# A change to a kernel

A Trainium2 kernel in Tile for eight cores. Each change is traced through the code before it is run; then its result is given, and at the end why.

## The inputs

From the reference program:

~~~python
kernel_name = 'mk_xattn_ffn_d2_seqx_r8_1f18a5'
~~~

The reference program's inputs, by name, type and shape, before any split over the cores:

~~~text
x: bfloat16 [8, 128, 128]
ctx_768: bfloat16 [8, 128, 96]
L0_xattn_Wq: bfloat16 [128, 128]
L0_xattn_bq: bfloat16 [128]
L0_xattn_Wkv: bfloat16 [256, 96]
L0_xattn_bkv: bfloat16 [256]
L0_xattn_Wo: bfloat16 [128, 128]
L0_xattn_bo: bfloat16 [128]
L0_ffn_router_w: bfloat16 [8, 128]
L0_ffn_expert_fc: bfloat16 [8, 128, 512]
L0_ffn_expert_proj: bfloat16 [8, 128, 512]
L1_xattn_Wq: bfloat16 [128, 128]
L1_xattn_bq: bfloat16 [128]
L1_xattn_Wk: bfloat16 [96, 128]
L1_xattn_bk: bfloat16 [128]
L1_xattn_Wv: bfloat16 [96, 128]
L1_xattn_bv: bfloat16 [128]
L1_xattn_Wo: bfloat16 [128, 128]
L1_xattn_bo: bfloat16 [128]
L1_ffn_Wg: bfloat16 [128, 8]
L1_ffn_bg: bfloat16 [8]
L1_ffn_W1: bfloat16 [8, 128, 256]
L1_ffn_b1: bfloat16 [8, 256]
L1_ffn_W2: bfloat16 [8, 256, 128]
L1_ffn_b2: bfloat16 [8, 128]
~~~

## The kernel

This version passes the check below.

~~~python
import math
import concourse.tile as tile
from concourse import bass, mybir
BF = mybir.dt.bfloat16
F32 = mybir.dt.float32
U32 = mybir.dt.uint32
I32 = mybir.dt.int32
ALU = mybir.AluOpType
ACT = mybir.ActivationFunctionType
AX = mybir.AxisListType
ENG = mybir.EngineType
SCALE = 1.0 / math.sqrt(8.0)
CLAMP = 10000.0
THRESH = 4224
Z_MIN, Z_MAX = 1e-20, 1e25
def input_shard_spec():
    b = ("core_a", "core_b", "hbm")
    return {"x": (b, None, None), "ctx_768": (b, None, None)}
def kernel(tc, ins, outs):
    nc = tc.nc
    out = outs[0]
    pe, dve, act, pool = nc.tensor, nc.vector, nc.scalar, nc.gpsimd
    mm = pe.matmul
    with (
        tc.sbuf_pool(name="sb", bufs=1) as sb,
        tc.sbuf_pool(name="wk", bufs=2) as wk,
        tc.psum_pool(name="pbig", bufs=4) as pbig,
        tc.psum_pool(name="psm", bufs=2) as psm,
        tc.psum_pool(name="pacc", bufs=2) as pacc,
        tc.manual_schedule(engines={ENG.PE, ENG.DVE, ENG.Activation, ENG.Pool, ENG.SP}),
    ):
        def T(shape, dt, name):
            return sb.tile(shape, dt, name=name)
        def small(shape, dt, name):
            return psm.tile(shape, dt, name=name, tag="small")
        def bank(shape, name):
            return pbig.tile(shape, F32, name=name, tag="big")
        ident = T([128, 128], BF, "ident")
        ones = T([128, 512], BF, "ones")
        eps = T([128, 1], F32, "eps")
        iota8 = T([128, 8], F32, "iota8")
        v1 = [T([128, 16, 9], BF, f"v1_{i}") for i in range(2)]
        wkp = [T([97, 4, 136], BF, f"wkp{i}") for i in range(2)]
        bkv = T([97, 256], BF, "bkv")
        wv0 = T([97, 16, 8], BF, "wv0")
        ctxT = T([97, 128], BF, "ctxT")
        e8 = T([128, 8, 128], BF, "e8")
        xs = T([128, 128], BF, "xs")
        ctx = T([128, 96], BF, "ctx")
        wkv = T([128, 2, 96], BF, "wkv")
        wq0 = T([128, 128], BF, "wq0")
        wo0 = T([128, 128], BF, "wo0")
        rw = T([8, 128], BF, "rw")
        fc = T([128, 8, 512], BF, "fc")
        proj = T([128, 8, 512], BF, "proj")
        wq1 = T([128, 128], BF, "wq1")
        wk1 = T([97, 128], BF, "wk1")
        wv1 = T([97, 128], BF, "wv1")
        wo1 = T([128, 128], BF, "wo1")
        wg = T([128, 8], BF, "wg")
        w1 = T([128, 8, 256], BF, "w1")
        w2 = T([128, 8, 2, 128], BF, "w2")
        b1 = T([128, 256], BF, "b1")
        row = T([128, 520], BF, "row")
        ROW = {}
        off = 0
        for n, w in (("L0_xattn_bq", 128), ("L0_xattn_bo", 128),
                     ("L1_xattn_bq", 128), ("L1_xattn_bo", 128), ("L1_ffn_bg", 8)):
            ROW[n] = row[:, off:off + w]
            off += w
        def ldrow(n, dst=None):
            src = ins[n][:] if len(ins[n].shape) == 1 else ins[n][:].flatten()
            nc.sync.dma_start(out=ROW[n][0:1] if dst is None else dst, in_=src.unsqueeze(0))
        dve.memset(ones[:, 0:128], 1.0)
        dve.memset(row[:], 0.0)
        nc.sync.dma_start(out=xs[:], in_=ins["x"][0])
        pool.memset(ident[:], 1.0)
        pool.affine_select(out=ident[:], in_=ident[:], compare_op=ALU.is_equal, fill=0.0, base=0,
                           pattern=[[-1, 128]], channel_multiplier=1)
        pool.memset(b1[:], 0.0)
        b2 = T([128, 128], BF, "b2")
        pool.memset(b2[:], 0.0)
        mask4 = T([128, 4], BF, "mask4")
        pool.memset(mask4[:], 0.0)
        for p in range(4):
            pool.memset(mask4[32 * p:32 * p + 32, p:p + 1], 1.0)
        act.dma_start(out=ctx[:], in_=ins["ctx_768"][0])
        nc.sync.dma_start(out=wkv[:], in_=ins["L0_xattn_Wkv"].rearrange("(a p) c -> p a c", p=128))
        nc.sync.dma_start(out=wq0[:], in_=ins["L0_xattn_Wq"][:, :])
        ldrow("L0_xattn_bkv", bkv[96:97, :])
        act.preload_act_table_set("natural_log_exp_and_others")
        ldrow("L0_xattn_bq")
        nc.sync.dma_start(out=wo0[:], in_=ins["L0_xattn_Wo"][:, :])
        ldrow("L0_xattn_bo")
        nc.sync.dma_start(out=rw[:], in_=ins["L0_ffn_router_w"][:, :])
        nc.sync.dma_start(out=wk1[0:96, :], in_=ins["L1_xattn_Wk"][:, :])
        ldrow("L1_xattn_bk", wk1[96:97, :])
        nc.sync.dma_start(out=wv1[0:96, :], in_=ins["L1_xattn_Wv"][:, :])
        ldrow("L1_xattn_bv", wv1[96:97, :])
        nc.sync.dma_start(out=wq1[:], in_=ins["L1_xattn_Wq"][:, :])
        ldrow("L1_xattn_bq")
        ldrow("L1_xattn_bo")
        nc.sync.dma_start(out=wo1[:], in_=ins["L1_xattn_Wo"][:, :])
        nc.sync.dma_start(out=wg[:], in_=ins["L1_ffn_Wg"][:, :])
        ldrow("L1_ffn_bg")
        nc.sync.dma_start(out=b1[0:8, :], in_=ins["L1_ffn_b1"][:, :])
        nc.sync.dma_start(out=b2[0:8, :], in_=ins["L1_ffn_b2"][:, :])
        dve.memset(eps[:], 1e-5)
        dve.memset(wkp[0][:], 0.0)
        dve.memset(ctxT[96:97, :], 1.0)
        for i in range(2):
            dve.memset(v1[i][:, :, 8:9], 1.0)
        center = T([128, 128], BF, "center")
        dve.tensor_scalar(out=center[:], in0=ident[:], scalar1=-1.0 / 128, scalar2=None, op0=ALU.add)
        pool.memset(wkp[1][:], 0.0)
        pool.memset(ones[:, 128:512], 1.0)
        for e in range(0, 8, 2):
            pool.dma_start(out=proj[:, e:e + 2], in_=ins["L0_ffn_expert_proj"][e:e + 2].rearrange("e d h -> d e h"))
        for e in range(0, 8, 2):
            pool.dma_start(out=fc[:, e:e + 2], in_=ins["L0_ffn_expert_fc"][e:e + 2].rearrange("e d h -> d e h"))
        def lhs_pad(t, v):
            f = t.rearrange("c v k -> c (v k)")
            return f[:, 128 * v:128 * v + 128]
        fast = [True]
        spare = [None]
        def warm(n):
            if fast[0] and n > 0:
                if spare[0] is None:
                    spare[0] = pacc.tile([128, 512], F32, name="acc", tag="acc")
                for _ in range(n):
                    mm(spare[0][:, 0:128], lhsT=ones[:, 0:128], rhs=ones[:, 0:128], start=True, stop=True)
        def take():
            t = spare[0]
            spare[0] = None
            return pacc.tile([128, 512], F32, name="acc", tag="acc") if t is None else t
        def transpose_ps(src, rows, cols, name="tp"):
            ps = small([cols, rows], BF, name)
            pe.transpose(ps[:], src, ident[:rows, :rows])
            return ps
        def copy(eng, out_, in_):
            if eng is act:
                act.copy(out=out_, in_=in_)
            else:
                eng.tensor_copy(out=out_, in_=in_)
        def transpose(src, rows, cols, name, eng=dve):
            ps = transpose_ps(src, rows, cols)
            dst = T([cols, rows], BF, name)
            copy(eng, dst[:], ps[:])
            return dst
        def moments(src):
            st = wk.tile([128, 6], F32, name="st", tag="st")
            dve.bn_stats(out=st[:], in_=src)
            mv = wk.tile([128, 2], F32, name="mv", tag="mv")
            dve.bn_aggr(out=mv[:], in_=st[:])
            return mv
        def log_var(mv):
            lg = wk.tile([128, 1], F32, name="lg", tag="lg")
            act.activation(lg[:], mv[:, 1:2], ACT.Ln, bias=eps[:])
            return lg
        def power(lg, exponent):
            rs = wk.tile([128, 1], F32, name="rs", tag="rs")
            act.activation(rs[:], lg[:], ACT.Exp, scale=exponent)
            return rs
        def stats(src):
            mv = moments(src)
            return mv, power(log_var(mv), -0.5)
        def normal(src, mv, rs, name):
            xn = T([128, 128], BF, "xn" + name)
            dve.tensor_scalar(out=xn[:], in0=src, scalar1=mv[:, 0:1], scalar2=rs[:], op0=ALU.subtract, op1=ALU.mult)
            return xn
        def normalize(src, mv, rs, name):
            return transpose(normal(src, mv, rs, name)[:], 128, 128, "xT" + name)
        def keys(i):
            kps = bank([128, 4, 128], "kps")
            for v in range(4):
                mm(kps[:, v], lhsT=lhs_pad(wkp[i][:], v), rhs=ctxT[:], start=True, stop=True)
            k = T([128, 4, 128], BF, f"kexp{i}")
            act.copy(out=k[:].rearrange("r v m -> r (v m)"), in_=kps[:].rearrange("r v m -> r (v m)"))
            return k
        def values(i, w, eng, pl=None):
            vps = pl.tile([128, 16, 8], F32, name="vps", tag="big") if pl else small([128, 16, 8], F32, "vps")
            mm(vps[:], lhsT=ctxT[:], rhs=w, start=True, stop=True)
            copy(eng, v1[i][:, :, 0:8], vps[:])
        def query_bias(bq):
            qps = small([128, 128], F32, "qps")
            mm(qps[:], lhsT=bq, rhs=ones[:, 0:128], start=True, stop=False)
            return qps
        warm(21)
        mv, rs = stats(xs[:])
        copy(dve, ctxT[0:96, :], transpose_ps(ctx[:], 128, 96)[:])
        warm(3)
        ps = pbig.tile([96, 2, 128], BF, name="tp2", tag="big")
        for a in range(2):
            pe.transpose(ps[:, a], wkv[:, a], ident[:])
        wkvh = ps[:].rearrange("c a (h k j) -> c (a h) k j", h=8, k=2)
        bkvh = bkv[96:97, :].rearrange("o (h k j) -> o h k j", h=16, k=2)
        def pad_dst(t):
            return t.rearrange("c v (q k) -> c v q k", k=8)[:, :, 0:16:4, :]
        act.copy(out=pad_dst(wkp[0][0:96]), in_=wkvh[:, :, 0, :].rearrange("c (p v) j -> c v p j", v=4))
        act.copy(out=wv0[0:96], in_=wkvh[:, :, 1, :])
        xn = normal(xs[:], mv, rs, "0")
        dve.tensor_copy(out=pad_dst(wkp[0][96:97]), in_=bkvh[:, :, 0, :].rearrange("o (p v) j -> o v p j", v=4))
        warm(1)
        wq0T = transpose(wq0[:], 128, 128, "wq0T")
        warm(1)
        xT = transpose(xn[:], 128, 128, "xT0")
        dve.tensor_copy(out=wv0[96:97], in_=bkvh[:, :, 1, :])
        kexp0 = keys(0)
        qps = query_bias(ROW["L0_xattn_bq"])
        projT = T([128, 8, 4, 128], BF, "projT")
        def proj_task(e, eng, big=False):
            t = []
            def f():
                t.append(pbig.tile([128, 4, 128], BF, name="tppb", tag="big") if big else small([128, 4, 128], BF, "tpp"))
                for c in range(4):
                    pe.transpose(t[0][:, c], proj[:, e, c * 128:(c + 1) * 128], ident[:])
            def g():
                copy(eng, projT[:, e].rearrange("h c d -> h (c d)"), t[0][:].rearrange("h c d -> h (c d)"))
            return f, g
        recs = T([128, 2, 16], F32, "recs")
        m80 = T([128, 8], F32, "m80")
        m8 = T([128, 8], F32, "m81")
        def query(qps, xT, wqT):
            mm(qps[:], lhsT=wqT, rhs=xT[:], start=False, stop=True)
            q = wk.tile([128, 128], BF, name="q", tag="q")
            dve.tensor_copy(out=q[:], in_=qps[:])
            return q
        def mix(O, rec):
            dve.reciprocal(out=rec, in_=O[:, :, 8])
            On = wk.tile([128, 16, 8], BF, name="On", tag="On")
            dve.tensor_tensor(out=On[:], in0=O[:, :, 0:8], in1=rec.unsqueeze(2).to_broadcast([128, 16, 8]), op=ALU.mult)
            return On
        def attention(i, q, kexp, v, hook, fill, SB=None, xT=None):
            O = take()[:, 0:144].rearrange("q (h j) -> q h j", j=9)
            S = []
            for p in range(4):
                if SB:
                    S.append(SB[p] if p < 2 else bias_s(p))
                    for j in range(4):
                        mm(S[p][:, j], lhsT=fold[:, p, j], rhs=xT[:], start=False, stop=j == 3, skip_group_check=True)
                    continue
                S.append(bank([128, 4, 128], "S"))
                r = slice(32 * p, 32 * p + 32)
                for j in range(4):
                    mm(S[p][:, j], lhsT=kexp[r, j, :], rhs=q[r, :], start=True, stop=True)
            PT = []
            for p in range(4):
                pt = wk.tile([128, 512], BF, name="PT", tag="PT", bufs=4)
                act.activation(pt[:], S[p][:].rearrange("k v q -> k (v q)"), ACT.Exp, scale=SCALE)
                PT.append(pt)
            for p in range(4):
                if p < 3 or i:
                    hook(p)
                warm(fill[p])
                av(O, PT[p], v, p)
            if not i:
                hook(3)
            return mix(O, recs[:, i])
        def attention_max(q, kexp, v, clamp):
            O = take()[:, 0:144].rearrange("q (h j) -> q h j", j=9)
            for p in range(4):
                S = bank([128, 4, 128], "S")
                r = slice(32 * p, 32 * p + 32)
                for j in range(4):
                    mm(S[:, j], lhsT=q[r, :], rhs=kexp[r, j, :], start=True, stop=True)
                sc = wk.tile([128, 4, 128], F32, name="sc", tag="sc")
                dve.tensor_scalar(out=sc[:], in0=S[:], scalar1=SCALE, scalar2=None, op0=ALU.mult)
                if clamp:
                    dve.tensor_scalar(out=sc[:], in0=sc[:], scalar1=clamp, scalar2=-clamp, op0=ALU.min, op1=ALU.max)
                mx = wk.tile([128, 4], F32, name="mx", tag="mx")
                dve.tensor_reduce(out=mx[:], in_=sc[:], axis=AX.X, op=ALU.max)
                dve.tensor_tensor(out=sc[:], in0=sc[:], in1=mx[:].unsqueeze(2).to_broadcast([128, 4, 128]), op=ALU.subtract)
                P = wk.tile([128, 4, 128], BF, name="P", tag="P")
                act.activation(P[:].rearrange("q v k -> q (v k)"), sc[:].rearrange("q v k -> q (v k)"), ACT.Exp)
                ps = small([128, 4, 128], BF, "tpp")
                for j in range(4):
                    pe.transpose(ps[:, j], P[:, j], ident[:])
                pt = wk.tile([128, 512], BF, name="PT", tag="PT", bufs=4)
                dve.tensor_copy(out=pt[:], in_=ps[:].rearrange("k v q -> k (v q)"))
                av(O, pt, v, p)
            rec = wk.tile([128, 16], F32, name="rec", tag="rec")
            return mix(O, rec[:])
        def av(O, pt, v, p):
            for i in range(4):
                mm(O[:, 4 * p + i, :], lhsT=pt[:, i * 128:(i + 1) * 128], rhs=v[:, 4 * p + i, :], start=True, stop=True)
        def out0_start():
            x1 = take()[:, 0:128]
            mm(x1, lhsT=ident[:], rhs=xs[:], start=True, stop=False)
            mm(x1, lhsT=ones[:, 0:128], rhs=ROW["L0_xattn_bo"], start=False, stop=False)
            xc = small([128, 128], F32, "xc")
            mm(xc[:], lhsT=center[:], rhs=xsT, start=True, stop=False)
            mm(xc[:], lhsT=boc[:], rhs=ones[:, 0:128], start=False, stop=False)
            return x1, xc
        def out0_end(On, x1, xc, after0, after1):
            oT = transpose(On[:].rearrange("q h j -> q (h j)"), 128, 128, "oT0")
            after0()
            mm(xc[:], lhsT=woc, rhs=oT[:], start=False, stop=True)
            mm(x1, lhsT=oT[:], rhs=wo0T, start=False, stop=True)
            after1()
            xT = T([128, 128], BF, "xT1")
            dve.tensor_copy(out=xT[:], in_=xc[:])
            return xT, x1
        def ffn0(xT, x1, tail=()):
            i80 = T([128, 8], U32, "i80")
            i80f = T([128, 1], F32, "i80f")
            oh = T([128, 8], BF, "oh")
            ohs = T([128, 4], F32, "ohs")
            xe = T([128, 4, 128], BF, "xe")
            def up0(e):
                h = bank([128, 4, 128], "h")
                for c in range(4):
                    mm(h[:, c], lhsT=fc[:, e, c * 128:(c + 1) * 128], rhs=xT[:] if e < 4 else xe[:, e - 4], start=True, stop=True)
                return h
            lps = small([128, 8], F32, "lps")
            mm(lps[:], lhsT=xT[:], rhs=rwT, start=True, stop=True)
            hs = {e: up0(e) for e in range(3)}
            st = wk.tile([128, 6], F32, name="st", tag="st")
            dve.bn_stats(out=st[:], in_=x1)
            dve.max(out=m80[:], in_=lps[:])
            mv = wk.tile([128, 2], F32, name="mv", tag="mv")
            dve.bn_aggr(out=mv[:], in_=st[:])
            if fast[0]:
                dve.tensor_scalar(out=oh[:], in0=lps[:], scalar1=m80[:, 0:1], scalar2=None, op0=ALU.is_ge)
            else:
                dve.max_index(out=i80[:], in_max=m80[:], in_values=lps[:])
                dve.tensor_copy(out=i80f[:], in_=i80[:, 0:1])
                dve.tensor_scalar(out=oh[:], in0=iota8[:], scalar1=i80f[:], scalar2=None, op0=ALU.is_equal)
            x1c = wk.tile([128, 128], F32, name="nacc", tag="xacc", bufs=4)
            dve.tensor_copy(out=x1c[:], in_=x1)
            mk = small([128, 4, 128], F32, "mask")
            for e in range(4):
                mm(mk[:, e], lhsT=oh[:, e + 4:e + 5].to_broadcast([128, 128]), rhs=ident[:], start=True, stop=True)
            hs[3] = up0(3)
            sq = {}
            rl = {}
            o2 = {}
            def relu0(e, eng=act):
                r = wk.tile([128, 512], BF, name="r", tag="r", bufs=6)
                h = hs[e][:].rearrange("h c t -> h (c t)")
                if eng is act:
                    act.activation(r[:], h, ACT.Relu)
                else:
                    eng.tensor_scalar(out=r[:], in0=h, scalar1=0.0, scalar2=None, op0=ALU.max)
                rl[e] = r
            def sq0(e, eng):
                s = wk.tile([128, 512], BF, name="s", tag="s", bufs=6)
                if eng is act:
                    act.activation(s[:], rl[e][:], ACT.Square)
                else:
                    eng.tensor_tensor(out=s[:], in0=rl[e][:], in1=rl[e][:], op=ALU.mult)
                sq[e] = s
            om = []
            def down0(e):
                if e < 4:
                    o2[e] = take() if e == 3 else small([128, 128], F32, "o2s")
                elif not om:
                    om.append(take())
                o = o2[e][:, 0:128] if e < 4 else om[0][:, 0:128]
                for c in range(4):
                    mm(o, lhsT=sq[e][:, c * 128:(c + 1) * 128], rhs=projT[:, e, c],
                       start=c == 0 and e <= 4, stop=c == 3 and (e < 4 or e == 7))
            acc = [x1c[:]]
            def comb0(e):
                n = wk.tile([128, 128], F32, name="nacc", tag="xacc", bufs=4)
                o, g = (o2[e][:, 0:128], ohs[:, e:e + 1]) if e < 4 else (om[0][:, 0:128], rs2[:])
                dve.scalar_tensor_tensor(out=n[:], in0=o, scalar=g, in1=acc[0], op0=ALU.mult, op1=ALU.add)
                acc[0] = n[:]
            def mask0(a):
                dve.tensor_tensor(out=xe[:, a:a + 2], in0=mk[:, a:a + 2], in1=xT[:].unsqueeze(1).to_broadcast([128, 2, 128]), op=ALU.mult)
            relu0(0)
            lg = log_var(mv)
            relu0(1, dve)
            sq0(0, pool)
            relu0(2)
            rs2 = power(lg, -1.0)
            sq0(1, pool)
            mask0(0)
            mask0(2)
            relu0(3)
            dve.tensor_scalar(out=ohs[:], in0=oh[:, 0:4], scalar1=rs2[:], scalar2=None, op0=ALU.mult)
            hs[4] = up0(4)
            sq0(2, dve)
            relu0(4)
            hs[5] = up0(5)
            down0(0)
            hs[6] = up0(6)
            relu0(5)
            sq0(3, dve)
            comb0(0)
            sq0(4, dve)
            down0(2)
            hs[7] = up0(7)
            relu0(6)
            comb0(2)
            down0(3)
            relu0(7)
            sq0(7, act)
            sq0(5, dve)
            down0(1)
            comb0(3)
            down0(4)
            sq0(6, dve)
            down0(5)
            comb0(1)
            if tail:
                tail[0]()
            down0(6)
            down0(7)
            if tail:
                tail[1]()
            comb0(7)
            return acc[0]
        mine = T([128, 128], BF, "mine")
        def bias1(k):
            h = bank([128, 2, 2, 128], "h1")
            for c in range(2):
                mm(h[:, c], lhsT=b1[:, c::2], rhs=e8[:, 2 * k:2 * k + 2, :], start=c == 0, stop=False, skip_group_check=True)
            return h
        def ffn1(On, x2h, x2l, hb, check=None):
            y = take()[:, 0:128]
            if check:
                check[0]()
            mm(y, lhsT=ones[:, 0:128], rhs=ROW["L1_xattn_bo"], start=True, stop=False)
            mm(y, lhsT=ident[:], rhs=x2h[:], start=False, stop=False)
            mm(y, lhsT=ident[:], rhs=x2l[:], start=False, stop=False)
            hb.append(bias1(2))
            o2 = []
            def bias2(e, n, o):
                o = o[:, 0:128 * n]
                for j in range(n):
                    mm(o[:, 128 * j:128 * j + 128], lhsT=e8[:, e + j], rhs=b2[:], start=j == 0, stop=False, skip_group_check=True)
                o2.extend(o[:, 128 * j:128 * j + 128] for j in range(n))
            oT = transpose(On[:].rearrange("q h j -> q (h j)"), 128, 128, "oT1")
            warm(2)
            hb.append(bias1(3))
            mm(y, lhsT=oT[:], rhs=wo1[:], start=False, stop=True)
            mv = moments(y)
            rs = power(log_var(mv), -0.5)
            x3 = T([128, 128], F32, "x3")
            dve.tensor_copy(out=x3[:], in_=y)
            act.preload_act_table(ACT.Gelu)
            if check:
                check[1]()
            lps = small([128, 8], F32, "lps")
            mm(lps[:], lhsT=ones[:, 0:128], rhs=bgp[0][:], start=True, stop=False)
            mm(lps[:], lhsT=ones[:, 0:128], rhs=bgp[1][:], start=False, stop=False)
            warm(18)
            if check:
                check[2]()
            xT = normalize(x3[:], mv, rs, "3")
            b01 = take()
            b23 = take()
            bias2(0, 1, b01)
            lpa = b01[:, 128:136]
            mm(lpa, lhsT=ones[:, 0:128], rhs=bgp[0][:], start=False, stop=False, skip_group_check=True)
            mm(lpa, lhsT=ones[:, 0:128], rhs=bgp[1][:], start=False, stop=False, skip_group_check=True)
            def up1(k):
                for j in range(2):
                    for c in range(2):
                        mm(hb[k][:, c, j], lhsT=w1[:, 2 * k + j, c::2], rhs=xT[:], start=False, stop=c == 1 and j == 1, skip_group_check=True)
            mm(lps[:], lhsT=xT[:], rhs=wgp[0][:], start=False, stop=False)
            mm(lps[:], lhsT=xT[:], rhs=wgp[1][:], start=False, stop=True)
            mm(lpa, lhsT=xT[:], rhs=wgp[0][:], start=False, stop=False, skip_group_check=True)
            mm(lpa, lhsT=xT[:], rhs=wgp[1][:], start=False, stop=True, skip_group_check=True)
            up1(0)
            bias2(1, 1, small([128, 128], F32, "o2s"))
            up1(1)
            bias2(2, 2, b23)
            up1(2)
            i8 = T([128, 8], U32, "i81")
            i8f = T([128, 2], F32, "i8f")
            th = T([128, 8], F32, "th")
            mk = T([128, 8], F32, "mk")
            mk2 = T([128, 8], F32, "mk2")
            rt = T([128, 8], F32, "rt")
            ge = T([128, 8], F32, "ge")
            zz = T([128, 1], F32, "zz")
            sm = T([128, 1], F32, "sm")
            dn = T([128, 1], F32, "dn")
            gl = {}
            def gelu(k, j=None):
                if k not in gl:
                    gl[k] = wk.tile([128, 2, 2, 128], BF, name="gl", tag="gl", bufs=4)
                if j is None:
                    act.activation(gl[k][:].rearrange("h a b t -> h (a b t)"), hb[k][:].rearrange("h a b t -> h (a b t)"), ACT.Gelu)
                else:
                    act.activation(gl[k][:, :, j], hb[k][:, :, j], ACT.Gelu)
            dve.max(out=m8[:], in_=lps[:])
            dve.max_index(out=i8[:], in_max=m8[:], in_values=lps[:])
            act.activation(th[:], lpa, ACT.Tanh, scale=-1.0, bias=m8[:, 0:1])
            gelu(0, 0)
            gelu(0, 1)
            dve.tensor_copy(out=i8f[:], in_=i8[:, 0:2])
            dve.tensor_scalar(out=th[:], in0=th[:], scalar1=1.0, scalar2=None, op0=ALU.add)
            dve.tensor_scalar(out=mk[:], in0=iota8[:], scalar1=i8f[:, 0:1], scalar2=None, op0=ALU.is_equal)
            dve.reciprocal(out=rt[:], in_=th[:])
            dve.scalar_tensor_tensor(out=mk2[:], in0=iota8[:], scalar=i8f[:, 1:2], in1=mk[:], op0=ALU.is_equal, op1=ALU.add)
            dve.scalar_tensor_tensor(out=ge[:], in0=rt[:], scalar=0.5, in1=mk2[:], op0=ALU.subtract, op1=ALU.mult, accum_out=sm[:])
            r4 = T([128, 4], F32, "r4")
            pool.tensor_tensor(out=r4[:], in0=rt[:, 0:4], in1=rt[:, 4:8], op=ALU.add)
            pool.tensor_tensor(out=r4[:, 0:2], in0=r4[:, 0:2], in1=r4[:, 2:4], op=ALU.add)
            pool.tensor_tensor(out=zz[:], in0=r4[:, 0:1], in1=r4[:, 1:2], op=ALU.add)
            pool.tensor_scalar(out=zz[:], in0=zz[:], scalar1=1e-9, scalar2=-4e-9, op0=ALU.mult, op1=ALU.add)
            pool.tensor_tensor(out=zz[:], in0=zz[:], in1=sm[:], op=ALU.add)
            acc_ = {}
            def down1(e):
                for c in range(2):
                    mm(o2[e], lhsT=gl[e // 2][:, c, e % 2], rhs=w2[:, e, c], start=False, stop=c == 1, skip_group_check=True)
            def comb1(e):
                n = wk.tile([128, 128], F32, name="nacc", tag=f"yacc{e % 2}", bufs=2)
                if e > 1:
                    dve.scalar_tensor_tensor(out=n[:], in0=o2[e], scalar=ge[:, e:e + 1], in1=acc_[e % 2][:], op0=ALU.mult, op1=ALU.add)
                else:
                    dve.tensor_scalar(out=n[:], in0=o2[e], scalar1=ge[:, e:e + 1], scalar2=None, op0=ALU.mult)
                acc_[e % 2] = n
            down1(0)
            bias2(4, 2, bank([128, 512], "o2b"))
            down1(1)
            up1(3)
            comb1(0)
            comb1(1)
            gelu(1)
            down1(2)
            down1(3)
            bias2(6, 2, bank([128, 512], "o2b"))
            comb1(2)
            comb1(3)
            dve.reciprocal(out=dn[:], in_=zz[:])
            for k in (2, 3):
                gelu(k)
                down1(2 * k)
                down1(2 * k + 1)
                comb1(2 * k)
                comb1(2 * k + 1)
            xa = T([128, 128], F32, "xa")
            dve.scalar_tensor_tensor(out=xa[:], in0=acc_[0][:], scalar=dn[:], in1=x3[:], op0=ALU.mult, op1=ALU.add)
            dve.scalar_tensor_tensor(out=mine[:], in0=acc_[1][:], scalar=dn[:], in1=xa[:], op0=ALU.mult, op1=ALU.add)
        def split(x):
            hi = T([128, 128], BF, "hi")
            lo = T([128, 128], BF, "lo")
            pool.tensor_copy(out=hi[:], in_=x)
            pool.tensor_tensor(out=lo[:], in0=x, in1=hi[:], op=ALU.subtract)
            return hi, lo
        pt = [proj_task(e, act if e in (3, 5, 6, 7) else dve, e > 2) for e in range(8)]
        boc = T([128, 128], BF, "boc")
        bs = T([128, 1], F32, "bs")
        pool.iota(iota8[:], pattern=[[1, 8]], base=0, channel_multiplier=0, allow_small_or_imprecise_dtypes=True)
        pool.tensor_copy(out=pad_dst(wkp[1][:]), in_=wk1[:].rearrange("c (p v j) -> c v p j", p=4, v=4))
        prep = T([128, 392], BF, "prep")
        wo0T, woc, xsT, rwT = prep[:, 0:128], prep[:, 128:256], prep[:, 256:384], prep[:, 384:392]
        wgp = [T([128, 8], BF, f"wgp{i}") for i in range(2)]
        bgp = [T([128, 8], BF, f"bgp{i}") for i in range(2)]
        for w, parts, n in ((wg[:], wgp, "w"), (ROW["L1_ffn_bg"], bgp, "b")):
            f = T([128, 8], F32, "tenth" + n)
            pool.tensor_scalar(out=f[:], in0=w, scalar1=0.1, scalar2=None, op0=ALU.mult)
            pool.tensor_copy(out=parts[0][:], in_=f[:])
            pool.tensor_tensor(out=parts[1][:], in0=f[:], in1=parts[0][:], op=ALU.subtract)
        q = query(qps, xT, wq0T[:])
        dve.tensor_reduce(out=bs[:], in_=ROW["L0_xattn_bo"], axis=AX.X, op=ALU.add)
        dve.tensor_scalar(out=bs[:], in0=bs[:], scalar1=-1.0 / 128, scalar2=None, op0=ALU.mult)
        dve.tensor_scalar(out=boc[:], in0=ROW["L0_xattn_bo"], scalar1=bs[:], scalar2=None, op0=ALU.add)
        values(0, wv0[:].rearrange("c h j -> c (h j)"), act)
        def hook0(p):
            if p == 0:
                pt[0][0]()
                pt[0][1]()
                ps = small([128, 392], F32, "prep")
                mm(ps[:, 256:384], lhsT=xs[:], rhs=ident[:], start=True, stop=True)
                mm(ps[:, 0:128], lhsT=wo0[:], rhs=ident[:], start=True, stop=True)
                mm(ps[:, 128:256], lhsT=wo0[:], rhs=center[:], start=True, stop=True)
                mm(ps[:, 384:392], lhsT=rw[:], rhs=ident[0:8, 0:8], start=True, stop=True)
                dve.tensor_copy(out=prep[:], in_=ps[:])
            elif p < 3:
                pt[p][0]()
                pt[p][1]()
            else:
                pt[3][0]()
                pt[4][0]()
        wqb = T([128, 128], BF, "wqb")
        bqm = T([128, 4], BF, "bqm")
        fold = T([128, 4, 4, 128], BF, "fold")
        fps = {}
        def fold_mm(p):
            fps[p] = bank([128, 4, 128], "fold")
            r = slice(32 * p, 32 * p + 32)
            mm(fps[p][:], lhsT=wqb[r, :], rhs=kv1[0][r], start=True, stop=True)
        def fold_copy(p):
            act.copy(out=fold[:, p], in_=fps[p][:])
        def bias_s(p):
            S = bank([128, 4, 128], "S")
            for j in range(4):
                mm(S[:, j], lhsT=kexp1[:, j, :], rhs=bqm[:, p:p + 1].to_broadcast([128, 128]), start=j == 0, stop=False, skip_group_check=True)
            return S
        On = attention(0, q, kexp0, v1[0], hook0, (2, 1, 1, 0))
        pt[3][1]()
        pt[4][1]()
        pt[5][0]()
        pt[5][1]()
        x1, xc = out0_start()
        def after0():
            wps = bank([128, 129], "wqb")
            mm(wps[:, 0:128], lhsT=wq1[:], rhs=ident[:], start=True, stop=True)
            mm(wps[:, 128:129], lhsT=ROW["L1_xattn_bq"], rhs=ones[:, 0:1], start=True, stop=True)
            dve.tensor_copy(out=wqb[:], in_=wps[:, 0:128])
            dve.tensor_scalar(out=bqm[:], in0=mask4[:], scalar1=wps[:, 128:129], scalar2=None, op0=ALU.mult)
            pt[6][0]()
            pt[6][1]()
        def after1():
            pt[7][0]()
            pt[7][1]()
        xT, x1 = out0_end(On, x1, xc, after0, after1)
        kv1 = []
        def tail0():
            kv1.append(keys(1))
        def tail1():
            for p in range(4):
                fold_mm(p)
            fold_copy(0)
        x2 = ffn0(xT, x1, (tail0, tail1))
        kexp1 = kv1[0]
        pool.dma_start(out=w1[:], in_=ins["L1_ffn_W1"].rearrange("e d h -> d e h"))
        x2h, x2l = split(x2)
        pool.tensor_copy(out=e8[:], in_=ident[:, 0:8].unsqueeze(2).to_broadcast([128, 8, 128]))
        pool.dma_start(out=w2[:], in_=ins["L1_ffn_W2"].rearrange("e (h c) d -> h e c d", c=2))
        mv = moments(x2)
        lg = log_var(mv)
        values(1, wv1[:], dve)
        rs = power(lg, -0.5)
        for p in (1, 2, 3):
            fold_copy(p)
        warm(13)
        SB = [bias_s(0)]
        warm(4)
        xT = normalize(x2, mv, rs, "2")
        SB.append(bias_s(1))
        hb = []
        def hook1(p):
            if p in (1, 2):
                hb.append(bias1(p - 1))
        On = attention(1, None, kexp1, v1[1], hook1, (0, 0, 0, 0), SB, xT)
        okc = T([128, 1], I32, "okc")
        below = T([128, 32], F32, "below")
        above = T([128, 32], F32, "above")
        good = T([128, 33], BF, "good")
        okp = []
        def check_rows():
            r = recs[:].rearrange("q l h -> q (l h)")
            pool.tensor_scalar(out=below[:], in0=r, scalar1=1.0 / Z_MIN, scalar2=None, op0=ALU.is_lt)
            pool.tensor_scalar(out=above[:], in0=r, scalar1=1.0 / Z_MAX, scalar2=None, op0=ALU.is_gt)
            pool.tensor_tensor(out=good[:, 0:32], in0=above[:], in1=below[:], op=ALU.mult)
            pool.tensor_scalar(out=good[:, 32:33], in0=m80[:, 0:1], scalar1=m80[:, 1:2], scalar2=None, op0=ALU.is_gt)
        def check_sum():
            okp.append(small([1, 33], F32, "okp"))
            mm(okp[0][:], lhsT=ones[:, 0:1], rhs=good[:], start=True, stop=True)
        def check_count():
            with nc.allow_low_precision("a count up to 4224"):
                dve.tensor_reduce(out=okc[0:1, :], in_=okp[0][:], axis=AX.X, op=ALU.add)
        ffn1(On, x2h, x2l, hb, check=(check_rows, check_sum, check_count))
        nok = nc.values_load(okc[0:1, 0:1], engines=[ENG.PE, ENG.DVE, ENG.Activation, ENG.Pool, ENG.SP], min_val=0, max_val=4224)
        with tc.If(nok < THRESH, preferred_fallthrough_block=False):
            fast[0] = False
            act.preload_act_table_set("natural_log_exp_and_others")
            mv, rs = stats(xs[:])
            xT = normalize(xs[:], mv, rs, "s0")
            On = attention_max(query(query_bias(ROW["L0_xattn_bq"]), xT, wq0T[:]), kexp0, v1[0], None)
            x1, xc = out0_start()
            xT, x1 = out0_end(On, x1, xc, lambda: None, lambda: None)
            x2 = ffn0(xT, x1)
            mv, rs = stats(x2)
            x2h, x2l = split(x2)
            xT = normalize(x2, mv, rs, "s2")
            On = attention_max(query(query_bias(ROW["L1_xattn_bq"]), xT, wq1[:]), kexp1, v1[1], CLAMP)
            ffn1(On, x2h, x2l, [bias1(0), bias1(1)])
        half = [T([32, 8, 2, 128], BF, f"every{h}") for h in range(2)]
        with tc.collective(replica_groups=[list(range(8))], shared_outs=half, sems=2) as cc:
            for h in range(2):
                cc.remote_dma_broadcast_einops(half[h], mine[64 * h:64 * h + 64, :], remote_sem=cc.sems[h],
                                               repeat="R (p two) f -> S p R two f", sizes={"two": 2})
            for h in range(2):
                cc.wait_inc(cc.sems[h], 16, acquire=[half[h]])
        for h in range(2):
            nc.sync.dma_start(out=out[:, 64 * h:64 * h + 64, :].rearrange("b (p two) d -> p b (two d)", two=2),
                              in_=half[h].rearrange("p b two d -> p b (two d)"))
~~~

## The check

Each version is built for the chip and then run in the instruction-level simulator with its race detector on. The run must end, and the outputs must be finite and agree with the reference within bounds. A version can fail by a data race, a semaphore race, a deadlock, NaN or inf, wrong values, a read of memory that it has not written, or a refusal by the build. The simulator fills memory that was never written with NaN and refuses most reads of bytes that still belong to an earlier tile. Tile gives a tile its slot at its first write; tiles of one tag take their slots in the order in which the code first writes them, while other ready work may be reordered; a deadlock over slots is found when the kernel is built.

## Change 1, to the kernel above

~~~diff
--- before.py
+++ after.py
@@ -316,6 +316,8 @@
             hs = {e: up0(e) for e in range(3)}
             st = wk.tile([128, 6], F32, name="st", tag="st")
             dve.bn_stats(out=st[:], in_=x1)
+            if tail:
+                tail[2]()
             dve.max(out=m80[:], in_=lps[:])
             mv = wk.tile([128, 2], F32, name="mv", tag="mv")
             dve.bn_aggr(out=mv[:], in_=st[:])
@@ -541,7 +543,7 @@
             pool.tensor_copy(out=hi[:], in_=x)
             pool.tensor_tensor(out=lo[:], in0=x, in1=hi[:], op=ALU.subtract)
             return hi, lo
-        pt = [proj_task(e, act if e in (3, 5, 6, 7) else dve, e > 2) for e in range(8)]
+        pt = [proj_task(e, act if e in (4, 6, 7) else dve, e > 2) for e in range(8)]
         boc = T([128, 128], BF, "boc")
         bs = T([128, 1], F32, "bs")
         pool.iota(iota8[:], pattern=[[1, 8]], base=0, channel_multiplier=0, allow_small_or_imprecise_dtypes=True)
@@ -550,16 +552,18 @@
         wo0T, woc, xsT, rwT = prep[:, 0:128], prep[:, 128:256], prep[:, 256:384], prep[:, 384:392]
         wgp = [T([128, 8], BF, f"wgp{i}") for i in range(2)]
         bgp = [T([128, 8], BF, f"bgp{i}") for i in range(2)]
-        for w, parts, n in ((wg[:], wgp, "w"), (ROW["L1_ffn_bg"], bgp, "b")):
-            f = T([128, 8], F32, "tenth" + n)
-            pool.tensor_scalar(out=f[:], in0=w, scalar1=0.1, scalar2=None, op0=ALU.mult)
-            pool.tensor_copy(out=parts[0][:], in_=f[:])
-            pool.tensor_tensor(out=parts[1][:], in0=f[:], in1=parts[0][:], op=ALU.subtract)
+        def tenths():
+            for w, parts, n in ((wg[:], wgp, "w"), (ROW["L1_ffn_bg"], bgp, "b")):
+                f = T([128, 8], F32, "tenth" + n)
+                pool.tensor_scalar(out=f[:], in0=w, scalar1=0.1, scalar2=None, op0=ALU.mult)
+                pool.tensor_copy(out=parts[0][:], in_=f[:])
+                pool.tensor_tensor(out=parts[1][:], in0=f[:], in1=parts[0][:], op=ALU.subtract)
         q = query(qps, xT, wq0T[:])
         dve.tensor_reduce(out=bs[:], in_=ROW["L0_xattn_bo"], axis=AX.X, op=ALU.add)
         dve.tensor_scalar(out=bs[:], in0=bs[:], scalar1=-1.0 / 128, scalar2=None, op0=ALU.mult)
         dve.tensor_scalar(out=boc[:], in0=ROW["L0_xattn_bo"], scalar1=bs[:], scalar2=None, op0=ALU.add)
         values(0, wv0[:].rearrange("c h j -> c (h j)"), act)
+        start0 = []
         def hook0(p):
             if p == 0:
                 pt[0][0]()
@@ -573,17 +577,19 @@
             elif p < 3:
                 pt[p][0]()
                 pt[p][1]()
+                if p == 2:
+                    start0.extend(out0_start())
             else:
-                pt[3][0]()
-                pt[4][0]()
-        wqb = T([128, 128], BF, "wqb")
+                for e in (3, 4, 5):
+                    pt[e][0]()
+        wqb = T([128, 129], BF, "wqb")
         bqm = T([128, 4], BF, "bqm")
         fold = T([128, 4, 4, 128], BF, "fold")
         fps = {}
         def fold_mm(p):
             fps[p] = bank([128, 4, 128], "fold")
             r = slice(32 * p, 32 * p + 32)
-            mm(fps[p][:], lhsT=wqb[r, :], rhs=kv1[0][r], start=True, stop=True)
+            mm(fps[p][:], lhsT=wqb[r, 0:128], rhs=kv1[0][r], start=True, stop=True)
         def fold_copy(p):
             act.copy(out=fold[:, p], in_=fps[p][:])
         def bias_s(p):
@@ -591,24 +597,21 @@
             for j in range(4):
                 mm(S[:, j], lhsT=kexp1[:, j, :], rhs=bqm[:, p:p + 1].to_broadcast([128, 128]), start=j == 0, stop=False, skip_group_check=True)
             return S
-        On = attention(0, q, kexp0, v1[0], hook0, (2, 1, 1, 0))
+        On = attention(0, q, kexp0, v1[0], hook0, (2, 2, 0, 0))
         pt[3][1]()
         pt[4][1]()
-        pt[5][0]()
-        pt[5][1]()
-        x1, xc = out0_start()
+        wps = []
         def after0():
-            wps = bank([128, 129], "wqb")
-            mm(wps[:, 0:128], lhsT=wq1[:], rhs=ident[:], start=True, stop=True)
-            mm(wps[:, 128:129], lhsT=ROW["L1_xattn_bq"], rhs=ones[:, 0:1], start=True, stop=True)
-            dve.tensor_copy(out=wqb[:], in_=wps[:, 0:128])
-            dve.tensor_scalar(out=bqm[:], in0=mask4[:], scalar1=wps[:, 128:129], scalar2=None, op0=ALU.mult)
+            wps.append(take())
+            mm(wps[0][:, 0:128], lhsT=wq1[:], rhs=ident[:], start=True, stop=True)
+            mm(wps[0][:, 128:129], lhsT=ROW["L1_xattn_bq"], rhs=ones[:, 0:1], start=True, stop=True)
+            pt[5][1]()
             pt[6][0]()
             pt[6][1]()
         def after1():
             pt[7][0]()
             pt[7][1]()
-        xT, x1 = out0_end(On, x1, xc, after0, after1)
+        xT, x1 = out0_end(On, *start0, after0, after1)
         kv1 = []
         def tail0():
             kv1.append(keys(1))
@@ -616,8 +619,12 @@
             for p in range(4):
                 fold_mm(p)
             fold_copy(0)
-        x2 = ffn0(xT, x1, (tail0, tail1))
+        def middle():
+            dve.tensor_copy(out=wqb[:], in_=wps[0][:, 0:129])
+            pool.tensor_tensor(out=bqm[:], in0=mask4[:], in1=wqb[:, 128:129].to_broadcast([128, 4]), op=ALU.mult)
+        x2 = ffn0(xT, x1, (tail0, tail1, middle))
         kexp1 = kv1[0]
+        tenths()
         pool.dma_start(out=w1[:], in_=ins["L1_ffn_W1"].rearrange("e d h -> d e h"))
         x2h, x2l = split(x2)
         pool.tensor_copy(out=e8[:], in_=ident[:, 0:8].unsqueeze(2).to_broadcast([128, 8, 128]))
~~~

### Trace

1. Hunks in order.
 - `ffn0`: `tail[2]()` is called after `bn_stats`.
 - `pt`: the ACT copies are now e in (4, 6, 7); e = 3 and 5 move to DVE and 4 to ACT.
 - The wgp/bgp loop becomes `tenths()`.
 - `start0` list; `hook0(2)` runs `out0_start()` (tags "acc" and "small"); hook 3 emits transposes 3, 4, 5 (tag "big").
 - `wqb` grows to [128,129]; `fold_mm` slices 0:128.
 - Fills become (2, 2, 0, 0); pt5 and `out0_start` leave the place after attention.
 - `after0`: `wps` comes from `take()` instead of `bank`; the wqb/bqm work leaves; `pt[5][1]` enters.
 - `out0_end(On, *start0, ...)`; `middle` copies 129 columns on DVE and forms `bqm` on Pool; `tenths()` is called after ffn0.

2. Tag "acc", two slots, fast path. `warm(21)` writes acc A. `attention(0)` takes A as O, leaving `spare` None. At p=0, `warm(2)` creates acc B; at p=1, `warm(2)` reuses it. At p=2 `hook(2)` calls `out0_start`, whose `take()` returns B as x1 and clears `spare`. Would a later warm overwrite x1 or ask for a third slot? fill[2] and fill[3] are 0 and `warm` requires `n > 0`, so no further tile arises inside attention. O in A is still accepting av(2) and av(3), in another bank from x1. Closed by the fills.

3. `after0` runs `wps.append(take())` with `spare` None, so it requests a new acc tile C. Both slots are A (O) and B (x1). A is released after `mix`, whose two DVE instructions come before the oT0 transpose, and PE has already passed `transpose(On...)` at that point. C goes to A's slot. No wait points forward.

4. Next acc requests: `down0(3)` takes D, `down0(4)` takes E for `om`. Slots hold x1 (readers `bn_stats`, `x1c` copy) and C (reader `tensor_copy(out=wqb...)`). All three readers are on DVE near the head of ffn0. Does any DVE instruction ahead of them wait on D or E? Ahead are the xT copy and bn_stats, needing only out0's matmuls. comb0(3) and comb0(4..7) come much later. So D and E get slots. `o2[3]` is read by comb0(3), `om` by comb0(7), and `warm(13)` then asks for a free one as before. No cycle.

5. Tag "small", two slots. Sequence: vps, pt0, prep, pt1, pt2, xc, tp(oT0), lps. xc is now held from hook 2 until `dve.tensor_copy(out=xT[:], in_=xc[:])`. xc needs pt1's slot, freed by `pt[1][1]`, queued on DVE before. While xc is held, the only other small is the oT0 transpose, which uses pt2's slot, freed by `pt[2][1]`. Transposes 3 to 5 have `big=True` since e > 2. Then lps waits on xT anyway, and needs tp's slot, already copied. Holding xc longer does not jam PE.

6. Tag "big", four slots: S0..S3 in attention, then tppb 3, 4, 5 emitted after av(3). They need three of the S banks, each released by its Exp on ACT; all four Exps precede any ACT copy of these transposes. tppb 6 takes the last S bank. tppb 7 needs the slot of an earlier tppb, such as tppb 3, copied by `pt[3][1]`, now on DVE right after `mix`. h0, h1, h2 need the rest of tppb 3 to 6, of which 4 is copied on ACT after attention, 5 on DVE in `after0` and 6 on ACT in `after0`; h3 can take 7's (ACT in `after1`). `pt[5][1]` on DVE sits after the oT0 copy and before the xT copy, and waits only on PE work done earlier. The old wqb bank is gone, which frees pressure. PE's queue order against each copier is acyclic.

7. PE inputs in the earlier `out0_start`. `mm(xc[:], lhsT=center[:], rhs=xsT...)` reads prep columns 256:384, written by `dve.tensor_copy(out=prep[:], in_=ps[:])` in hook 0. `boc` is written on DVE before attention begins. `ident`, `xs`, `ones[:, 0:128]` and row L0_xattn_bo were all written or loaded earlier. DVE does not wait for av(2) before `mix`, so PE waiting on prep is harmless.

8. Open accumulation groups: x1 and xc now stay open while av, transposes 3 to 5 and the wps matmuls run. The Trainium skill says a `first_mm` clears the written-bits of its whole bank over the quadrants written, and two open groups in one bank × quadrant that both use it break. x1 is alone in B; xc alone in its small bank; O in A; the transposes in big banks. wps's two start=True matmuls share C, but each is a single complete matmul on disjoint columns, and clearing bits leaves data alone. Sums survive.

9. `start0.extend(out0_start())` appends x1 and xc, so the call expands to `out0_end(On, x1, xc, after0, after1)`, matching its five parameters. The slow path still calls `out0_start` itself.

10. `middle`. `dve.tensor_copy(out=wqb[:], in_=wps[0][:, 0:129])` reads PSUM fp32 on VectorE, a legal reader, and writes 129 bf16 columns to SBUF; shapes agree. Then `pool.tensor_tensor(out=bqm[:], in0=mask4[:], in1=wqb[:, 128:129].to_broadcast([128, 4]), op=ALU.mult)`. Does Pool touch PSUM, which the skill forbids? Operands are mask4, wqb and bqm, all SBUF. Column 128 starts at byte 256 of a row, aligned to 2 bytes. The broadcast has shape [128, 4], matching. Each Pool core reads its own partitions, and the wqb dependence on DVE is tracked.

11. Is rounding the bias to bf16 a loss? Column 128 is the sum over partitions of the zeroed row tile times ones, so only partition 0 contributes: each value is a bf16 bias exactly. bf16 times a 0/1 mask gives the same bqm as before. The value is preserved.

12. Readers: `fold_mm` uses `wqb[r, 0:128]` in tail1, after `middle` in program order, and dim 0 still steps one tensor row. `bias_s` reads bqm after ffn0. Does Pool's place for bqm block anything? It precedes `sq0(0, pool)` and waits only for the wqb copy, which waits only for PE's finished wps matmuls. The slow path passes `tail=()`, so `if tail` skips index 2.

13. `tenths()` runs on Pool after ffn0, before the w1 DMA. Outside `tenths()`, readers of wgp and bgp are in `ffn1` only, called later, also inside the If; both are written unconditionally before it. wg and ROW["L1_ffn_bg"] are loaded at the start. `for w, parts, n` is now local, and no outer code uses those leftovers. wqb grows by two bytes a partition.

14. projT coverage: every e keeps an f and a g, the g of 0, 1, 2 in the hooks; of 3 and 4 after attention; of 5 and 6 in after0; of 7 in after1. `g` indexes `t[0]`, appended by `f` earlier in each case. No slice goes unwritten before `down0`.

15. Weighing. No fault was found. The riskiest new access is `wps` in the two-slot acc tag alongside x1, with xc held across attention's end. It closes because fill[2] and fill[3] are 0, O is freed by `mix`, and the wqb and x1c copies sit on DVE before any wait on `down0`. The forecast is that the run ends with the same values as before.

Verdict before the run: it passes the check (chance of passing: 90 in 100).

### Result

The version passed the check.

## Why change 1 passed

A near version deadlocked:

~~~text
concourse.bass_interp.DeadlockException: Deadlock detected!
Tile acc_351 (needed by I-352, InstMatmult from kernel.py::131) is waiting for a slot of tag 'acc' (without tag= or offset=, a tile's tag is its name) of pool 'pacc' (bufs=2); all of that tag's slots are held by acc_192, acc_322.
If the tiles on a line above must be live at the same time, raise bufs= for their tag or give some of them another tag.
Core 0, ins I-353, InstMatmult from kernel.py::285 deadlocked waiting for instruction I-352, InstMatmult from kernel.py::131 to start in instruction I-353
[cut]
~~~

From that version to this one:

~~~diff
--- before.py
+++ after.py
@@ -598,5 +598,5 @@
                 mm(S[:, j], lhsT=kexp1[:, j, :], rhs=bqm[:, p:p + 1].to_broadcast([128, 128]), start=j == 0, stop=False, skip_group_check=True)
             return S
-        On = attention(0, q, kexp0, v1[0], hook0, (2, 1, 1, 0))
+        On = attention(0, q, kexp0, v1[0], hook0, (2, 2, 0, 0))
         pt[3][1]()
         pt[4][1]()
~~~

The easiest place to break is the two-slot tag "acc". `hook0(2)` now runs `out0_start()`, whose `take()` hands over the spare tile as x1 and sets `spare[0] = None`. From there O and x1 fill both slots: O is still to be written by `av` for p = 2 and 3, and x1 is read only in `ffn0`. Any later `warm(n)` with n > 0 inside that attention would need a third tile. The fills `(2, 2, 0, 0)` prevent it, because `warm` acts only on `n > 0`.

The near version kept `(2, 1, 1, 0)`. After `hook(2)`, `warm(1)` found no spare and requested a tile: the message names acc_351, waiting with both slots held by acc_192 and acc_322, which are O and x1, the only two tiles of that tag the code has made by then. The queued matmul I-353 stands behind I-352, so O is never finished and never released.

`after0` may call `take()` because `mix` has finished with O by the time PE passes the `On` transpose. x1 and that tile are then freed by early DVE reads in `ffn0`, before anything on DVE waits for `down0(3)` or `down0(4)`.

The trace in hindsight. The forecast was right. Step 2 decided it: `spare` is None after `hook(2)` and both remaining fills are 0, exactly what the near version's message confirms. Step 3 closes the next request through `mix`, and step 4 closes D and E. Step 4 is loose in two places: `dve.max`, which waits for the lps matmul, also stands ahead of the x1c copy, and of comb0(4..7) the code calls only comb0(7); its conclusion stands, since that matmul waits on neither D nor E. The pass settles the doubts on the held xc slot, the "big" rotation, the Pool `bqm` operand and the open groups, for the simulator. Step 8 rests on the skill page's bank rule and the separate tiles. How the chip runs this is not run.

To carry over. When an accumulator's start is moved earlier into a region whose filler matmuls borrow a spare from the same tag, count the slots held from that point and check that no later filler there can request another tile while all are held by tiles whose remaining work stands behind it.
